# A change to a kernel

A Trainium2 kernel in Tile for eight cores. Each change is traced through the code before it is run; then its result is given, and at the end why.

## The inputs

From the reference program:

~~~python
kernel_name = 'mk_sandwich_d1_jaxref_r8_1efdc5'
~~~

The reference program's inputs, by name, type and shape, before any split over the cores:

~~~text
L0_attn_in_sequence_bwc: bfloat16 [2, 2048, 128]
L0_attn_projection_1nck: bfloat16 [1, 16, 128, 8]
L0_attn_halves: bfloat16 [16, 28]
L0_attn_diagonals_nk: bfloat16 [16, 8]
L0_attn_mixer_w: bfloat16 [128, 128]
L0_attn_mixer_b: bfloat16 [128]
L0_ffn_gate_w: bfloat16 [8, 128]
L0_ffn_beta: bfloat16 [8]
L0_ffn_gate_proj_w: bfloat16 [8, 128, 256]
L0_ffn_up_proj_w: bfloat16 [8, 128, 256]
L0_ffn_down_proj_w: bfloat16 [8, 256, 128]
L0_ffn_shared_gate_w: bfloat16 [1, 128, 256]
L0_ffn_shared_up_w: bfloat16 [1, 128, 256]
L0_ffn_shared_down_w: bfloat16 [1, 256, 128]
~~~

## The kernel

This version passes the check below.

~~~python
from contextlib import ExitStack
import ml_dtypes
import numpy as np
import concourse.bass as bass
from concourse import mybir
from concourse.libnrt import PhysicalAddress, get_dma_mask_from_physical
from concourse.replica_groups import logical_to_physical_core_id
A = mybir.AluOpType
F = mybir.ActivationFunctionType
X = mybir.AxisListType.X
bf = mybir.dt.bfloat16
f32 = mybir.dt.float32
E = mybir.EngineType
EPS = 1e-5
KSEL = 3
CHUNKS = ((0,), (1,), (2,), (3,))
NC = len(CHUNKS)
TIE = 1e-6
def input_shard_spec():
    return {"L0_attn_in_sequence_bwc": ("core_a", ("core_b", "hbm"), None)}
def _consts():
    mask = np.kron(np.eye(16), np.ones((8, 8))).astype(np.float32)
    sym = np.zeros((8, 8, 36), np.float32)
    iu, ju = np.triu_indices(8, 1)
    for n, (i, j) in enumerate(zip(iu, ju)):
        sym[i, j, n] = 1
        sym[j, i, n] = 1
    for d in range(8):
        sym[d, d, 28 + d] = 1
    sym = np.tile(sym.reshape(8, 288), (16, 1))
    tie = np.tile(-TIE / 2 * np.arange(8, dtype=np.float32), (128, 1))
    s3 = np.zeros((128, 2), np.float32)
    s3[:, 1] = 1
    s3[1] = (1, -1)
    return np.concatenate([mask, sym, tie, s3], 1).astype(ml_dtypes.bfloat16)
def kernel(tc, ins, outs):
    nc = tc.nc
    x = ins["L0_attn_in_sequence_bwc"]
    out = outs[0]
    c1_d = nc.inline_tensor(_consts(), name="c1")
    V, S, P, T = nc.vector, nc.scalar, nc.gpsimd, nc.tensor
    mm = T.matmul
    with ExitStack() as es:
        sb = es.enter_context(tc.sbuf_pool(name="sb", bufs=1))
        wk = es.enter_context(tc.sbuf_pool(name="wk", bufs=2))
        fw = {
            n: es.enter_context(tc.sbuf_pool(name="f" + n, bufs=b)) for n, b in (("sg", 19), ("hh", 6), ("xet", 8))
        }
        psg = es.enter_context(tc.psum_pool(name="psg", bufs=2))
        psu = es.enter_context(tc.psum_pool(name="psu", bufs=2))
        psm = es.enter_context(tc.psum_pool(name="psm", bufs=2))
        psa = es.enter_context(tc.psum_pool(name="psa", bufs=1))
        es.enter_context(tc.manual_schedule(engines={E.PE, E.DVE, E.Activation, E.SP, E.Pool}))
        def pst(tag, shape, dt=f32):
            pool = {"pg": psg, "pu": psu, "pm": psm, "aa": psa, "ab": psa}[tag]
            return pool.tile(shape, dt, name=tag)
        def sbt(shape, dt, name):
            return sb.tile(shape, dt, name=name)
        def bc(ap, n):
            return ap.rearrange("p (t o) -> p t o", o=1).to_broadcast([128, ap.shape[1], n])
        xs = sbt([128, 4, 128], bf, "xs")
        nc.sync.dma_start(out=xs[:, 0:2], in_=x[0, 0:256].rearrange("(p t) c -> p t c", t=2))
        q = sbt([128, 16, 8], bf, "q")
        nc.sync.dma_start(out=q[:], in_=ins["L0_attn_projection_1nck"][0].rearrange("n c k -> c n k"))
        for i in range(2):
            nc.sync.dma_start(
                out=xs[64 * i : 64 * i + 64, 2:4],
                in_=x[0, 256:512].rearrange("(j a i) c -> i a j c", j=2, i=2)[i],
            )
        c1t = sbt([128, 426], bf, "c1t")
        nc.sync.dma_start(out=c1t[:], in_=c1_d[:, :])
        msk, sym, tie, s3 = c1t[:, 0:128], c1t[:, 128:416], c1t[:, 416:424], c1t[0:3, 424:426]
        hd = sbt([128, 36], bf, "hd")
        hv = ins["L0_attn_halves"][:, :].rearrange("n (o i) -> n o i", o=1).to_broadcast([16, 8, 28])
        dv = ins["L0_attn_diagonals_nk"][:, :].rearrange("n (o i) -> n o i", o=1).to_broadcast([16, 8, 8])
        nc.sync.dma_start(out=hd[:, 0:28], in_=hv)
        nc.sync.dma_start(out=hd[:, 28:36], in_=dv)
        gwt = sbt([128, 8], bf, "gwt")
        nc.sync.dma_start(out=gwt[:], in_=ins["L0_ffn_gate_w"][:, :].rearrange("e c -> c e"))
        wm = sbt([128, 128], bf, "wm")
        nc.sync.dma_start(out=wm[:], in_=ins["L0_attn_mixer_w"][:, :])
        bcol = sbt([128, 1], bf, "bcol")
        nc.sync.dma_start(out=bcol[:], in_=ins["L0_attn_mixer_b"][:].rearrange("(c o) -> c o", o=1))
        betat = sbt([128, 8], bf, "betat")
        nc.sync.dma_start(out=betat[:], in_=ins["L0_ffn_beta"][:].partition_broadcast(128))
        wg = sbt([128, 9, 256], bf, "wg")
        wu = sbt([128, 9, 256], bf, "wu")
        wd = sbt([128, 9, 2, 128], bf, "wd")
        nc.sync.dma_start(out=wg[:, 8], in_=ins["L0_ffn_shared_gate_w"][0])
        nc.sync.dma_start(out=wu[:, 8], in_=ins["L0_ffn_shared_up_w"][0])
        nc.sync.dma_start(out=wd[:, 8], in_=ins["L0_ffn_shared_down_w"][0].rearrange("(p j) h -> p j h", j=2))
        def load_experts(w, name, h):
            e = slice(h * 4, h * 4 + 4)
            pat = "e (p j) h -> p e j h" if w is wd else "e h m -> h e m"
            kw = {"j": 2} if w is wd else {}
            return nc.sync.dma_start(out=w[:, e], in_=ins[f"L0_ffn_{name}_proj_w"][e].rearrange(pat, **kw))
        warm = sbt([128, 128], bf, "warm")
        V.memset(warm[:], 0.5)
        idf = sbt([128, 128], f32, "idf")
        V.memset(idf[:], 0.0)
        P.affine_select(
            out=idf[:], in_=idf[:], compare_op=A.not_equal, fill=1.0, base=0,
            pattern=[[-1, 128]], channel_multiplier=1,
        )
        dum = sbt([128, 2], f32, "dum")
        V.memset(dum[:], 1.0)
        epst = sbt([128, 1], f32, "epst")
        V.memset(epst[:], EPS)
        nhalf = sbt([128, 2], f32, "nhalf")
        V.memset(nhalf[:], -0.5)
        S.activation(dum[:, 0:1], dum[:, 1:2], F.Sqrt)
        pid = nc.vector.partition_id()
        base = (pid // 4) * 4
        idt = sbt([128, 128], bf, "idt")
        V.tensor_copy(idt[:], idf[:])
        idb = idt[:]
        jg = sbt([128, 144], bf, "jg")
        V.tensor_scalar(jg[:, 0:128], idf[:], -1.0 / 128, None, A.add)
        jc = jg[:, 0:128]
        def keep_warm(tile, n):
            for _ in range(n):
                mm(tile, warm[:], warm[:], start=True, stop=True)
        dt0 = pst("ab", [128, 128])
        keep_warm(dt0[:], 18)
        sall = sbt([128, 8, 8], f32, "sall")
        och = [sbt([128, len(ts), 128], bf, f"och{c}") for c, ts in enumerate(CHUNKS)]
        every = [sbt([(128, 64)[c // 2], 8, 1 + c // 2, 128], bf, f"ev{c}") for c in range(NC)]
        cc = es.enter_context(
            tc.collective(
                replica_groups=[list(range(8))], shared_outs=[sall[:]] + [ev[:] for ev in every], sems=1 + NC
            )
        )
        xt = sbt([128, 4, 128], bf, "xt")
        st = sbt([128, 4, 6], f32, "st")
        mv = sbt([128, 4, 2], f32, "mv")
        for h in range(2):
            px = pst("pm", [128, 2, 128], bf)
            for i in range(2):
                T.transpose(px[:, i], xs[:, 2 * h + i], idb)
            if h == 0:
                S.copy(xt[:, 0:2], px[:])
                keep_warm(dt0[:], 5)
                qf = q[:].rearrange("c n k -> c (n k)")
                pq = pst("pu", [128, 128])
                mm(pq[:], jc, qf, start=True, stop=True)
                qhl = sbt([128, 2, 128], bf, "qhl")
                S.copy(qhl[:, 0], pq[:])
                pqt = pst("pu", [128, 128])
                mm(pqt[:], qf, jc, start=True, stop=True)
        S.copy(xt[:, 2:4], px[:])
        m1, v1 = mv[:, :, 0], mv[:, :, 1]
        v1e = sbt([128, 4], f32, "v1e")
        rr1 = sbt([128, 4], f32, "rr1")
        for h in range(2):
            ts = slice(2 * h, 2 * h + 2)
            V.bn_stats(st[:, 2 * h], xs[:, 2 * h])
            if h:
                V.tensor_tensor(qhl[:, 1], pq[:], qhl[:, 0], A.subtract)
            V.bn_stats(st[:, 2 * h + 1], xs[:, 2 * h + 1])
            for t in (2 * h, 2 * h + 1):
                V.bn_aggr(mv[:, t], st[:, t])
            V.tensor_scalar(v1e[:, ts], v1[:, ts], EPS, None, A.add)
            V.reciprocal(rr1[:, ts], v1e[:, ts])
        r1 = sbt([128, 4], f32, "r1")
        sd1 = sbt([128, 4], f32, "sd1")
        for ts in (slice(0, 2), slice(2, 4)):
            S.activation(r1[:, ts], rr1[:, ts], F.Sqrt)
        mp = sbt([128, 8, 36], bf, "mp")
        P.tensor_tensor(
            mp[:],
            sym.rearrange("p (j i) -> p j i", j=8),
            hd[:].rearrange("p (o i) -> p o i", o=1).to_broadcast([128, 8, 36]),
            A.mult,
        )
        pz = [pst("pg", [128, 2, 128]), pst("pg", [128, 1, 128]), pst("aa", [128, 1, 128])]
        zs = sbt([128, 4, 128], bf, "zs")
        for p, ts in zip((pz[:1], pz[1:]), ((0, 1), (2, 3))):
            for k in range(2):
                for t in ts:
                    mm(
                        p[(t - ts[0]) % len(p)][:, t if t < 2 else 0], xt[:, t], qhl[:, k],
                        start=(k == 0 and t != 1), stop=(k == 1 and t != 0),
                    )
        V.tensor_tensor(zs[:, 0:2], pz[0][:], bc(r1[:, 0:2], 128), A.mult)
        S.activation(zs[:, 2], pz[1][:, 0], F.Copy, scale=r1[:, 2:3])
        V.tensor_scalar(zs[:, 3], pz[2][:, 0], r1[:, 3:4], None, A.mult)
        S.activation(sd1[:], v1e[:], F.Sqrt)
        qct = sbt([128, 128], f32, "qct")
        S.copy(qct[:], pqt[:])
        sd3 = sbt([128, 4, 3], bf, "sd3")
        P.tensor_copy(sd3[:, :, 0], sd1[:])
        P.tensor_copy(sd3[:, :, 1], sd3[:, :, 0])
        P.tensor_tensor(sd3[:, :, 2], sd1[:], sd3[:, :, 0], A.subtract)
        keep_warm(dt0[:], 6)
        pt = pst("pm", [128, 128])
        for t in range(4):
            mm(pt[:], zs[:, t], zs[:, t], start=(t == 0), stop=(t == 3))
        keep_warm(dt0[:], 8)
        m8 = sbt([128, 8], f32, "m8")
        V.tensor_reduce(m8[:], mp[:], X, A.add)
        tm = sbt([128, 128], f32, "tm")
        V.tensor_tensor(tm[:], pt[:], msk, A.mult)
        sc = sbt([128, 8], f32, "sc")
        V.tensor_reduce(sc[:], tm[:].rearrange("p (n l) -> p l n", n=16), X, A.add)
        mbd = sbt([128, 16, 8], f32, "mbd")
        P.tensor_tensor(
            mbd[:],
            msk.rearrange("p (n l) -> p n l", n=16),
            m8[:].rearrange("p (o l) -> p o l", o=1).to_broadcast([128, 16, 8]),
            A.mult,
        )
        inc = cc.remote_dma_broadcast_einops(
            sall[:], sc[:], remote_sem=cc.sems[0], repeat="R p f -> S p R f"
        )
        cc.wait_inc(cc.sems[0], inc, acquire=[sall[:]])
        pgc = pst("pu", [128, 8])
        mm(pgc[:], jc, gwt[:], start=True, stop=True)
        S.activation(jg[:, 128:136], pgc[:], F.Copy, scale=0.5)
        V.scalar_tensor_tensor(jg[:, 136:144], pgc[:], 0.5, jg[:, 128:136], A.mult, A.subtract)
        keep_warm(dt0[:], 4)
        e1 = sbt([128, 4], f32, "e1")
        P.tensor_scalar(e1[:], v1e[:], EPS, None, A.mult)
        bt = sbt([128, 8], f32, "bt")
        V.scalar_tensor_tensor(bt[:], betat[:], 0.5, tie, A.mult, A.add)
        pqm = pst("pu", [128, 128])
        mm(pqm[:], mbd[:].rearrange("p n l -> p (n l)"), qct[:], start=True, stop=True)
        keep_warm(dt0[:], 5)
        qmt = sbt([128, 128], f32, "qmt")
        S.copy(qmt[:], pqm[:])
        pw = pst("pu", [128, 136])
        mm(pw[:], wm[:], jg[:, 0:136], start=True, stop=False)
        mm(pw[:, 128:136], wm[:], jg[:, 136:144], start=False, stop=True)
        wma = sbt([128, 136], f32, "wma")
        S.copy(wma[:], pw[:])
        pb = pst("pu", [3, 136])
        s3f = sbt([3, 2], f32, "s3f")
        P.tensor_copy(s3f[:], s3)
        bh = sbt([3, 136], bf, "bh")
        b3c = bcol[:].to_broadcast([128, 3])
        mm(pb[:], b3c, jg[:, 0:136], start=True, stop=False)
        mm(pb[:, 128:136], b3c, jg[:, 136:144], start=False, stop=True)
        keep_warm(dt0[:], 3)
        S.copy(bh[:], pb[:])
        ssum = sbt([128, 8], f32, "ssum")
        ssum_i = V.tensor_reduce(ssum[:], sall[:, bass.ds(base, 4), :].rearrange("p r l -> p l r"), X, A.add)
        for h in range(2):
            for w, name in ((wg, "gate"), (wu, "up"), (wd, "down")):
                tc.add_manual_dep(
                    load_experts(w, name, h).ins,
                    ssum_i.ins.name,
                    mybir.DependencyInfo(mybir.DependencyClass.Sync, mybir.DependencyReason.DATA),
                    reason="exchange first",
                )
        sbd = sbt([128, 16, 8], f32, "sbd")
        V.tensor_tensor(
            sbd[:],
            msk.rearrange("p (n l) -> p n l", n=16),
            ssum[:].rearrange("p (o l) -> p o l", o=1).to_broadcast([128, 16, 8]),
            A.mult,
        )
        bs = sbt([3, 136], f32, "bs")
        V.tensor_scalar(bs[:], bh[:], s3f[:, 1:2], None, A.mult)
        b3 = sbt([3, 136], bf, "b3")
        V.scalar_tensor_tensor(b3[:], pb[:], s3f[:, 0:1], bs[:], A.mult, A.add)
        pv = pst("pm", [128, 136])
        mm(pv[:], sbd[:].rearrange("p n l -> p (n l)"), wma[:], start=True, stop=True)
        vv = sbt([128, 136], f32, "vv")
        S.copy(vv[:], pv[:])
        psd = pst("aa", [3, 4, 128], bf)
        for t in range(4):
            T.transpose(psd[:, t], sd3[:, t], idb)
        keep_warm(dt0[:], 3)
        sdt = sbt([3, 4, 128], bf, "sdt")
        S.copy(sdt[:], psd[:])
        pw2 = pst("pm", [128, 136])
        mm(pw2[:], qmt[:], vv[:], start=True, stop=True)
        keep_warm(dt0[:], 3)
        pu_ = [pst(t, [128, 128]) for t in ("pg", "pu", "aa", "ab")]
        for t in range(4):
            mm(pu_[t][:], sdt[:, t], b3[:, 0:128], start=True, stop=False)
        pxg = pst("pg", [128, 4, 8])
        for t in range(4):
            for k in range(2):
                mm(
                    pxg[:, t], xt[:, t], jg[:, 128 + 8 * k : 136 + 8 * k],
                    start=(t == 0 and k == 0), stop=(t == 3 and k == 1),
                )
        w2 = sbt([128, 2, 136], bf, "w2")
        S.copy(w2[:, 0], pw2[:])
        xg = sbt([128, 4, 8], f32, "xg")
        S.copy(xg[:], pxg[:])
        V.tensor_tensor(w2[:, 1], pw2[:], w2[:, 0], A.subtract)
        pug = pst("pm", [128, 4, 8])
        for k in range(2):
            for t in range(4):
                mm(pu_[t][:], xt[:, t], w2[:, k, 0:128], start=False, stop=(k == 1))
        for t in range(4):
            for k in range(2):
                mm(pug[:, t], xt[:, t], w2[:, k, 128:136], start=(t == 0 and k == 0), stop=False)
        for t in range(4):
            mm(pug[:, t], sdt[:, t], b3[:, 128:136], start=False, stop=(t == 3))
        dt1 = pst("pu", [128, 128])
        keep_warm(dt1[:], 38)
        ss = sbt([128, 4], f32, "ss")
        c2 = sbt([128, 4], f32, "c2")
        def square(t):
            ja = wk.tile([128, 128], f32, name="ja")
            S.activation(ja[:], pu_[t][:], F.Square, accum_out=ss[:, t : t + 1])
        def cov(t):
            jb = wk.tile([128, 128], f32, name="jb")
            V.scalar_tensor_tensor(
                jb[:], pu_[t][:], 1.0 / 64, xs[:, t], A.mult, A.mult, accum_out=c2[:, t : t + 1]
            )
        for f, ts in ((square, (0, 1)), (cov, (2, 3)), (square, (2, 3)), (cov, (0, 1))):
            for t in ts:
                f(t)
        t4 = {n: sbt([128, 4], f32, n) for n in ("a4", "ra", "g1", "g2", "p4", "v3", "rv", "r2", "r3")}
        r4s = {n: sbt([128, 4, 8], f32, n) for n in ("lg", "lh", "lr", "lb", "mx", "sel", "th")}
        r2, r3 = t4["r2"], t4["r3"]
        y1 = sbt([128, 4, 128], f32, "y1")
        x2 = sbt([128, 4, 128], bf, "x2")
        def make_y1(t):
            V.scalar_tensor_tensor(y1[:, t], pu_[t][:], r2[:, t : t + 1], xs[:, t], A.mult, A.add)
        V.scalar_tensor_tensor(t4["a4"][:], ss[:], 1.0 / 128, e1[:], A.mult, A.add)
        V.reciprocal(t4["ra"][:], t4["a4"][:])
        S.activation(r2[:], t4["ra"][:], F.Sqrt)
        V.scalar_tensor_tensor(t4["g1"][:], ss[:], 1.0 / 128, t4["ra"][:], A.mult, A.mult)
        V.tensor_tensor(t4["g2"][:], t4["g1"][:], v1e[:], A.add)
        V.tensor_tensor(t4["p4"][:], c2[:], r2[:], A.mult)
        V.tensor_tensor(r4s["lh"][:], pug[:], bc(r2[:], 8), A.mult)
        V.tensor_tensor(t4["v3"][:], t4["p4"][:], t4["g2"][:], A.add)
        V.tensor_tensor(r4s["lg"][:], r4s["lh"][:], xg[:], A.add)
        V.reciprocal(t4["rv"][:], t4["v3"][:])
        S.activation(r3[:], t4["rv"][:], F.Sqrt)
        S.activation(dum[:, 0:1], dum[:, 1:2], F.Silu)
        def make_x2(eng, t):
            eng.tensor_scalar(x2[:, t], y1[:, t], m1[:, t : t + 1], r3[:, t : t + 1], A.subtract, A.mult)
        xb = [None] * NC
        def make_xb(c):
            ts = CHUNKS[c]
            pxt = pst("pm", [128, len(ts), 128], bf)
            for i, t in enumerate(ts):
                T.transpose(pxt[:, i], x2[:, t], idb)
            if c == 0:
                keep_warm(dt1[:], 9)
            xb[c] = sbt([128, len(ts), 128], bf, f"xb{c}")
            (V.tensor_copy if c < 2 else S.copy)(xb[c][:], pxt[:])
        cw = sbt([128, 4, 8], bf, "cw")
        make_y1(0)
        make_x2(V, 0)
        V.tensor_tensor(r4s["lr"][:], r4s["lg"][:], bc(r3[:], 8), A.mult)
        S.activation(r4s["th"][:], r4s["lr"][:], F.Tanh)
        make_y1(1)
        make_x2(P, 1)
        V.tensor_tensor(
            r4s["lb"][:], r4s["lr"][:], bt[:].rearrange("p (o e) -> p o e", o=1).to_broadcast([128, 4, 8]), A.add
        )
        make_xb(0)
        for t in range(4):
            V.max(r4s["mx"][:, t], r4s["lb"][:, t])
        V.tensor_tensor(r4s["sel"][:], r4s["lb"][:], r4s["mx"][:, :, 1:2].to_broadcast([128, 4, 8]), A.is_ge)
        V.scalar_tensor_tensor(cw[:], r4s["th"][:], 1.0, r4s["sel"][:], A.add, A.mult)
        split = (((8,), (0, 1), (2, 3), (4, 5), (6, 7)), ((8, 0), (1, 2), (3, 4), (5, 6), (7,)))
        steps = [(c, es_) for c in range(NC) for es_ in split[c // 2]]
        NS = len(steps)
        first = {c: min(n for n in range(NS) if steps[n][0] == c) for c in range(NC)}
        last = {c: max(n for n in range(NS) if steps[n][0] == c) for c in range(NC)}
        sgs, pus, xes, hhs = {}, {}, {}, {}
        acc = [None] * NC
        ct = sbt([8, 4, 128], bf, "ct")
        cbc = sbt([128, 8, 4, 128], bf, "cbc")
        def new(n, tile):
            c, es_ = steps[n]
            w = len(es_) * 2 * len(CHUNKS[c]) * 128
            return tile[:, 0:w].rearrange("p (k j t q) -> p k j t q", k=len(es_), j=2, t=len(CHUNKS[c]))
        def project(n, tag, w, rhs):
            pt_ = new(n, pst(tag, [128, 512]))
            for k, e in enumerate(steps[n][1]):
                for j in range(2):
                    mm(pt_[:, k, j], w[:, e, j::2], rhs[k], start=True, stop=True)
            return pt_
        def gate(n):
            c, es_ = steps[n]
            pg = project(n, "pg", wg, [xb[c][:]] * len(es_))
            sgs[n] = new(n, fw["sg"].tile([128, 512], bf, name="sg"))
            S.activation(sgs[n], pg, F.Silu)
        def up(n):
            pus[n] = project(n, "pm" if n > 8 and n % 3 == 0 else "pu", wu, xes[n])
        def hidden(n):
            hhs[n] = new(n, fw["hh"].tile([128, 512], bf, name="hh"))
            V.tensor_tensor(hhs[n], sgs[n], pus[n], A.mult)
        def by_pe(n):
            return 0 < n <= KSEL
        def scaled(n):
            c, es_ = steps[n]
            t0, nt = CHUNKS[c][0], len(CHUNKS[c])
            xes[n] = [xb[c][:]] * len(es_)
            routed = [e for e in es_ if e != 8]
            if not routed:
                return
            e0, ne = routed[0], len(routed)
            xet = fw["xet"].tile([128, ne, nt, 128], bf, name="xet")
            xin = xb[c][:].rearrange("p (o t) q -> p o t q", o=1).to_broadcast([128, ne, nt, 128])
            if by_pe(n) or n == first[1] + 1:
                ps = pst("pm", [128, ne, nt, 128])
                for k, e in enumerate(routed):
                    mm(
                        ps[:, k], idt[0:8, e : e + 1].to_broadcast([8, 128]), ct[:, t0 : t0 + nt],
                        start=True, stop=True,
                    )
            if by_pe(n):
                V.tensor_tensor(xet[:], ps[:], xin, A.mult)
            else:
                if n == first[1] + 1:
                    S.copy(cbc[:, e0 : e0 + ne, t0 : t0 + nt], ps[:])
                P.tensor_tensor(xet[:], xin, cbc[:, e0 : e0 + ne, t0 : t0 + nt], A.mult)
            for k, e in enumerate(es_):
                if e != 8:
                    xes[n][k] = xet[:, e - e0]
        def spread(e, ts):
            nc.sync.dma_start(
                out=cbc[:, e, ts],
                in_=ct[e : e + 1, ts].rearrange("o (z t) q -> o z t q", z=1).to_broadcast(
                    [1, 128, ts.stop - ts.start, 128]
                ),
            )
        def down(n):
            c, es_ = steps[n]
            if n == first[c]:
                acc[c] = pst(("aa", "ab")[c % 2], [128, len(CHUNKS[c]), 128])
            for i in range(len(CHUNKS[c])):
                for k, e in enumerate(es_):
                    for j in range(2):
                        mm(
                            acc[c][:, i],
                            hhs[n][:, k, j, i],
                            wd[:, e, j],
                            start=(n == first[c] and i == 0 and k == 0 and j == 0),
                            stop=(n == last[c] and i == len(CHUNKS[c]) - 1 and k == len(es_) - 1 and j == 1),
                        )
        s4 = sbt([128, 4, 6], f32, "s4")
        v4 = sbt([128, 4, 2], f32, "v4")
        fc = sbt([128, 4, 128], f32, "fc")
        r4 = sbt([128, 4], f32, "r4")
        nm = sbt([128, 4], f32, "nm")
        ve = sbt([128, 4], f32, "ve")
        def norm(c, part):
            t = CHUNKS[c][0]
            col = slice(t, t + 1)
            if part == 0:
                V.bn_stats(s4[:, t], acc[c][:, 0])
            elif part == 1:
                V.bn_aggr(v4[:, t], s4[:, t])
            elif part == 2:
                V.tensor_scalar(ve[:, col], v4[:, t, 1:2], EPS, None, A.add)
                P.tensor_tensor(r4[:, col], ve[:, col], nhalf[:, 0:1], A.pow)
            elif part == 3:
                V.scalar_tensor_tensor(nm[:, col], v4[:, t, 0:1], -1.0, r4[:, col], A.mult, A.mult)
                S.activation(fc[:, t], acc[c][:, 0], F.Identity, bias=nm[:, col], scale=r4[:, col])
            if part == 4:
                V.tensor_tensor(och[c][:, 0], fc[:, t], y1[:, t], A.add)
        out8 = out[:, :, :].rearrange("b (r n) h -> (b r) n h", r=4)
        def store(c):
            if c < 2:
                o = out8[:, 0:256].rearrange("r (p t) h -> p r t h", t=2)[:, :, c : c + 1]
            else:
                o = out8[:, 128 * c : 128 * c + 128].rearrange("r (a i) h -> a r i h", i=2)
            nc.sync.dma_start(out=o, in_=every[c][:])
        def send(c):
            sem = cc.sems[1 + c]
            for arm in tc.SwitchCoreId([E.Pool, E.SP], n=128):
                r = arm.logical % 8
                phys = [
                    logical_to_physical_core_id(arm.logical - r + k, arm.node_id_4, trn_type="TRN2") for k in range(8)
                ]
                masks = [get_dma_mask_from_physical(p, phys[0]) for p in phys]
                home = PhysicalAddress.from_phys(phys[0], node_id=arm.node_id_4)
                if c < 2:
                    pairs = [
                        (every[c][:, r].rearrange("p t h -> p (t h)"), och[c][:].rearrange("p t h -> p (t h)"))
                    ]
                else:
                    pairs = [(every[c][:, r, i], och[c][64 * i : 64 * i + 64, 0]) for i in range(2)]
                for dst, src in pairs:
                    cc.remote_dma(
                        dst, src, remote_sem=sem, pid=home.pnc, routing_id=home.rid, dma_engine_mask=masks[r]
                    )
                if r == 0:
                    total = sum(bin(m).count("1") for m in masks) * len(pairs)
                    cc.wait_inc(sem, total, acquire=[every[c][:]])
                    store(c)
        def lead(n):
            return 5 if n < 6 else 4 if n < 10 else 3
        scaled(0)
        gate(0)
        up(0)
        gate(1)
        pc = pst("pm", [8, 4, 128], bf)
        for t in range(4):
            T.transpose(pc[:, t], cw[:, t], idb)
        make_y1(2)
        make_x2(P, 2)
        make_y1(3)
        gate(2)
        V.tensor_scalar(ct[:, 0], pc[:, 0], 0.5, None, A.mult)
        hidden(0)
        V.tensor_scalar(ct[:, 1:4], pc[:, 1:4], 0.5, None, A.mult)
        scaled(1)
        gate(3)
        gate(4)
        for e in (6, 7):
            spread(e, slice(0, 1))
        for e in (2, 3, 4, 5, 6, 7, 0, 1):
            spread(e, slice(1 if e > 1 else 2, 4))
        make_xb(1)
        gates, xets = 4, 1
        for n in range(NS):
            if n == 4:
                make_xb(2)
            if n == 9:
                make_xb(3)
            if n == 1:
                make_x2(P, 3)
            for k in range(xets + 1, min(n + (2 if n < 2 else 4), NS - 1) + 1):
                if n >= 2 or by_pe(k):
                    scaled(k)
                    xets = k
            for c in range(2):
                if n == last[c] + 2:
                    norm(c, 0)
                if n == last[c] + 3:
                    norm(c, 2)
                if n == last[c] + 4:
                    norm(c, 3)
                if n == last[c] + 5:
                    norm(c, 4)
                    send(c)
            if n == last[2] + 2:
                for part in range(3):
                    norm(2, part)
            if n == last[2] + 3:
                norm(2, 3)
                S.activation(dum[:, 0:1], dum[:, 1:2], F.Sqrt)
            if n + 1 < NS:
                up(n + 1)
                hidden(n + 1)
            for c in range(2):
                if n == last[c] + 2:
                    norm(c, 1)
            if n == last[2] + 4:
                norm(2, 4)
                send(2)
            if n >= 1:
                down(n - 1)
            while gates < min(n + lead(n), NS - 1):
                gates += 1
                gate(gates)
        down(NS - 1)
        c = NC - 1
        norm(c, 0)
        norm(c, 1)
        S.activation(r4[:, 3:4], v4[:, 3, 1:2], F.Sqrt, bias=epst[:])
        V.tensor_scalar(fc[:, 3], acc[c][:, 0], v4[:, 3, 0:1], None, A.subtract)
        V.reciprocal(r4[:, 3:4], r4[:, 3:4])
        V.scalar_tensor_tensor(och[c][:, 0], fc[:, 3], r4[:, 3:4], y1[:, 3], A.mult, A.add)
        send(c)
~~~

## The check

Each version is built for the chip and then run in the instruction-level simulator with its race detector on. The run must end, and the outputs must be finite and agree with the reference within bounds. A version can fail by a data race, a semaphore race, a deadlock, NaN or inf, wrong values, a read of memory that it has not written, or a refusal by the build. The simulator fills memory that was never written with NaN and refuses most reads of bytes that still belong to an earlier tile. Tile gives a tile its slot at its first write; tiles of one tag take their slots in the order in which the code first writes them, while other ready work may be reordered; a deadlock over slots is found when the kernel is built.

## Change 1, to the kernel above

~~~diff
--- before.py
+++ after.py
@@ -122,6 +122,8 @@
                 mm(tile, warm[:], warm[:], start=True, stop=True)
         dt0 = pst("ab", [128, 128])
         keep_warm(dt0[:], 18)
+        cw = sbt([128, 4, 128], bf, "cw")
+        P.memset(cw[:], 0.0)
         sall = sbt([128, 8, 8], f32, "sall")
         och = [sbt([128, len(ts), 128], bf, f"och{c}") for c, ts in enumerate(CHUNKS)]
         every = [sbt([(128, 64)[c // 2], 8, 1 + c // 2, 128], bf, f"ev{c}") for c in range(NC)]
@@ -217,7 +219,11 @@
         mm(pgc[:], jc, gwt[:], start=True, stop=True)
         S.activation(jg[:, 128:136], pgc[:], F.Copy, scale=0.5)
         V.scalar_tensor_tensor(jg[:, 136:144], pgc[:], 0.5, jg[:, 128:136], A.mult, A.subtract)
-        keep_warm(dt0[:], 4)
+        psd = pst("aa", [3, 4, 128], bf)
+        for t in range(4):
+            T.transpose(psd[:, t], sd3[:, t], idb)
+        sdt = sbt([3, 4, 128], bf, "sdt")
+        S.copy(sdt[:], psd[:])
         e1 = sbt([128, 4], f32, "e1")
         P.tensor_scalar(e1[:], v1e[:], EPS, None, A.mult)
         bt = sbt([128, 8], f32, "bt")
@@ -266,41 +272,34 @@
         mm(pv[:], sbd[:].rearrange("p n l -> p (n l)"), wma[:], start=True, stop=True)
         vv = sbt([128, 136], f32, "vv")
         S.copy(vv[:], pv[:])
-        psd = pst("aa", [3, 4, 128], bf)
-        for t in range(4):
-            T.transpose(psd[:, t], sd3[:, t], idb)
-        keep_warm(dt0[:], 3)
-        sdt = sbt([3, 4, 128], bf, "sdt")
-        S.copy(sdt[:], psd[:])
+        keep_warm(dt0[:], 8)
         pw2 = pst("pm", [128, 136])
         mm(pw2[:], qmt[:], vv[:], start=True, stop=True)
+        pu_ = [pst(t, [128, 128]) for t in ("pg", "pu", "aa", "ab")]
+        for t in range(4):
+            mm(pu_[t][:], sdt[:, t], b3[:, 0:128], start=True, stop=False)
         keep_warm(dt0[:], 3)
-        pu_ = [pst(t, [128, 128]) for t in ("pg", "pu", "aa", "ab")]
-        for t in range(4):
-            mm(pu_[t][:], sdt[:, t], b3[:, 0:128], start=True, stop=False)
-        pxg = pst("pg", [128, 4, 8])
+        w2 = sbt([128, 2, 136], bf, "w2")
+        S.copy(w2[:, 0], pw2[:])
+        V.tensor_tensor(w2[:, 1], pw2[:], w2[:, 0], A.subtract)
+        pug = pst("pm", [128, 4, 8])
+        for k in range(2):
+            for t in range(4):
+                mm(pu_[t][:], xt[:, t], w2[:, k, 0:128], start=False, stop=(k == 1))
+        for t in range(4):
+            for k in range(2):
+                mm(pug[:, t], xt[:, t], w2[:, k, 128:136], start=(t == 0 and k == 0), stop=False)
+        for t in range(4):
+            mm(pug[:, t], sdt[:, t], b3[:, 128:136], start=False, stop=(t == 3))
+        pxg = pst("pm", [128, 4, 8])
         for t in range(4):
             for k in range(2):
                 mm(
                     pxg[:, t], xt[:, t], jg[:, 128 + 8 * k : 136 + 8 * k],
                     start=(t == 0 and k == 0), stop=(t == 3 and k == 1),
                 )
-        w2 = sbt([128, 2, 136], bf, "w2")
-        S.copy(w2[:, 0], pw2[:])
-        xg = sbt([128, 4, 8], f32, "xg")
-        S.copy(xg[:], pxg[:])
-        V.tensor_tensor(w2[:, 1], pw2[:], w2[:, 0], A.subtract)
-        pug = pst("pm", [128, 4, 8])
-        for k in range(2):
-            for t in range(4):
-                mm(pu_[t][:], xt[:, t], w2[:, k, 0:128], start=False, stop=(k == 1))
-        for t in range(4):
-            for k in range(2):
-                mm(pug[:, t], xt[:, t], w2[:, k, 128:136], start=(t == 0 and k == 0), stop=False)
-        for t in range(4):
-            mm(pug[:, t], sdt[:, t], b3[:, 128:136], start=False, stop=(t == 3))
         dt1 = pst("pu", [128, 128])
-        keep_warm(dt1[:], 38)
+        keep_warm(dt1[:], 34)
         ss = sbt([128, 4], f32, "ss")
         c2 = sbt([128, 4], f32, "c2")
         def square(t):
@@ -314,6 +313,8 @@
         for f, ts in ((square, (0, 1)), (cov, (2, 3)), (square, (2, 3)), (cov, (0, 1))):
             for t in ts:
                 f(t)
+        xg = sbt([128, 4, 8], f32, "xg")
+        S.copy(xg[:], pxg[:])
         t4 = {n: sbt([128, 4], f32, n) for n in ("a4", "ra", "g1", "g2", "p4", "v3", "rv", "r2", "r3")}
         r4s = {n: sbt([128, 4, 8], f32, n) for n in ("lg", "lh", "lr", "lb", "mx", "sel", "th")}
         r2, r3 = t4["r2"], t4["r3"]
@@ -342,10 +343,9 @@
             for i, t in enumerate(ts):
                 T.transpose(pxt[:, i], x2[:, t], idb)
             if c == 0:
-                keep_warm(dt1[:], 9)
+                keep_warm(dt1[:], 7)
             xb[c] = sbt([128, len(ts), 128], bf, f"xb{c}")
             (V.tensor_copy if c < 2 else S.copy)(xb[c][:], pxt[:])
-        cw = sbt([128, 4, 8], bf, "cw")
         make_y1(0)
         make_x2(V, 0)
         V.tensor_tensor(r4s["lr"][:], r4s["lg"][:], bc(r3[:], 8), A.mult)
@@ -359,7 +359,7 @@
         for t in range(4):
             V.max(r4s["mx"][:, t], r4s["lb"][:, t])
         V.tensor_tensor(r4s["sel"][:], r4s["lb"][:], r4s["mx"][:, :, 1:2].to_broadcast([128, 4, 8]), A.is_ge)
-        V.scalar_tensor_tensor(cw[:], r4s["th"][:], 1.0, r4s["sel"][:], A.add, A.mult)
+        V.scalar_tensor_tensor(cw[:, :, 0:8], r4s["th"][:], 1.0, r4s["sel"][:], A.add, A.mult)
         split = (((8,), (0, 1), (2, 3), (4, 5), (6, 7)), ((8, 0), (1, 2), (3, 4), (5, 6), (7,)))
         steps = [(c, es_) for c in range(NC) for es_ in split[c // 2]]
         NS = len(steps)
@@ -367,7 +367,7 @@
         last = {c: max(n for n in range(NS) if steps[n][0] == c) for c in range(NC)}
         sgs, pus, xes, hhs = {}, {}, {}, {}
         acc = [None] * NC
-        ct = sbt([8, 4, 128], bf, "ct")
+        ct = sbt([128, 4, 128], bf, "ct")
         cbc = sbt([128, 8, 4, 128], bf, "cbc")
         def new(n, tile):
             c, es_ = steps[n]
@@ -405,7 +405,7 @@
                 ps = pst("pm", [128, ne, nt, 128])
                 for k, e in enumerate(routed):
                     mm(
-                        ps[:, k], idt[0:8, e : e + 1].to_broadcast([8, 128]), ct[:, t0 : t0 + nt],
+                        ps[:, k], idt[:, e : e + 1].to_broadcast([128, 128]), ct[:, t0 : t0 + nt],
                         start=True, stop=True,
                     )
             if by_pe(n):
@@ -495,7 +495,7 @@
         gate(0)
         up(0)
         gate(1)
-        pc = pst("pm", [8, 4, 128], bf)
+        pc = pst("pm", [128, 4, 128], bf)
         for t in range(4):
             T.transpose(pc[:, t], cw[:, t], idb)
         make_y1(2)
@@ -538,15 +538,14 @@
             if n == last[2] + 2:
                 for part in range(3):
                     norm(2, part)
-            if n == last[2] + 3:
-                norm(2, 3)
-                S.activation(dum[:, 0:1], dum[:, 1:2], F.Sqrt)
             if n + 1 < NS:
                 up(n + 1)
                 hidden(n + 1)
             for c in range(2):
                 if n == last[c] + 2:
                     norm(c, 1)
+            if n == last[2] + 3:
+                norm(2, 3)
             if n == last[2] + 4:
                 norm(2, 4)
                 send(2)
@@ -555,6 +554,8 @@
             while gates < min(n + lead(n), NS - 1):
                 gates += 1
                 gate(gates)
+                if gates == NS - 1:
+                    S.activation(dum[:, 0:1], dum[:, 1:2], F.Sqrt)
         down(NS - 1)
         c = NC - 1
         norm(c, 0)
~~~

### Trace

1. Hunks in the diff's order.
- `cw` becomes `[128, 4, 128]` bf, allocated early, with `P.memset(cw[:], 0.0)`.
- After `pgc`, `keep_warm(dt0[:], 4)` gives way to `psd` (tag `aa`), four transposes, and `sdt` with its copy.
- After `vv`, the old `psd` block goes and `keep_warm(dt0[:], 8)` comes. The `pu_` tiles (tags `pg`, `pu`, `aa`, `ab`) and their first matmuls move above the remaining `keep_warm(dt0[:], 3)`. `w2` and `pug` move up, and `pxg` moves from tag `pg` to `pm`, after `pug`.
- `keep_warm(dt1[:], 38)` becomes 34, and 9 becomes 7.
- The `xg` copy moves below the square/cov calls.
- The `cw` write narrows to `cw[:, :, 0:8]`. `ct` and `pc` grow to 128 partitions, and the spreading matmul contracts over 128 rows.
- `norm(2, 3)` moves below `up`/`hidden`, and the Sqrt preload moves to the last gate.

2. `cw` and the memset. The columns 8 to 127 are read by `T.transpose(pc[:, t], cw[:, t], idb)`. The memset writes all 512 columns on GpSimd, and the later Vector write covers columns 0 to 7 of each t. Tile records the WAW between them, so every transposed byte is written. An SBUF memset is a legal GpSimd operation.

3. `pc` and `ct`. `pc` is 4 × 128 × 2 B = 1024 B per partition, inside one 2 KiB bank. `ct[:, 0]` and `ct[:, 1:4]` are both written from `pc` on all 128 partitions. Rows 8 to 127 are exact zeros. The stationary `idt[:, e : e + 1].to_broadcast([128, 128])` is 1 in row e only, so the product is row e of `ct`, as with eight rows. `spread` still reads `ct[e : e + 1, ts]`. Values are unchanged. The added SBUF is about 1 KiB less 64 B for `cw`; `ct` has the same free size.

4. `psd` moved up. Are its inputs written? `sd3` columns 0, 1 and 2 are written by the three `P.` instructions above `pt`. Tag `aa` has one slot, last held by `pz[2]`, whose last reader is `V.tensor_scalar(zs[:, 3], pz[2][:, 0], ...)`, traced earlier and waiting on nothing from `psd`. The ScalarE copy into `sdt` follows `jg[:, 128:136]` and needs only those transposes. Then `pu_[2]` takes `aa` after that copy. This place is sound.

5. Tag `pm`, two slots, in first-write order: px0 (slot 0), px1 (1), `pt` (0), `pv` (1), `pw2` (0), `pug` (1), `pxg` (0), then `pxt` and `pc`. `pxg` waits for the readers of `pw2`, namely `S.copy(w2[:, 0], pw2[:])` and the Vector subtract, both before it and not dependent on it. `pug` is last read into `lh`, which precedes `make_y1(0)`. `pxg` is read by the moved `S.copy(xg[:], pxg[:])`, ahead of the first `lg` use. No cycle appears in this tag.

6. Tag `pg`, two slots: `pz[0]`, `pz[1]`, `pu_[0]`, then gate(0) in the slot of `pz[1]`, and gate(1) after `make_y1(0)`. Tag `pu`: `pq`, `pqt`, `pgc`, `pqm`, `pw`, `pb`, `pu_[1]`, `dt1`. `pu_[1]` waits for `wma`'s copy, and `dt1` waits for `b3`, which reads `pb`. Both readers stand before, and `pu_`'s own first matmul needs `b3` anyway.

7. Tag `ab`. The pool is `psa` with `bufs=1`, so one slot, held by `dt0 = pst("ab", [128, 128])` from its first write at `keep_warm(dt0[:], 18)`. The next tile of the tag is `pu_[3]`. The question is whether every access of `dt0` precedes its first write. In the new order the TensorE code runs: `keep_warm(dt0[:], 8)`; `mm(pw2[:], ...)`; `mm(pu_[0])`, `mm(pu_[1])`, `mm(pu_[2])`, `mm(pu_[3])`; then `keep_warm(dt0[:], 3)`. Formerly those three warm matmuls stood above `pu_ = [...]`, so `dt0` was finished.

8. By hand at t = 0, 1, 2: slots in `pg`, `pu` and `aa` become free as in steps 4 and 6. At t = 3, `mm(pu_[3][:], sdt[:, 3], ...)` is the first write and needs the `ab` slot. The release of `dt0` depends on all its accessors, including the three matmuls after it. Those matmuls are on the same engine and later in the code.

9. Could the scheduler place the three warm matmuls ahead? They read only `warm` and would be ready. But the kernel enters `tc.manual_schedule(engines={E.PE, E.DVE, E.Activation, E.SP, E.Pool})`, and PE is in that set, which by its name keeps the written order. The implementation of that call is not printed, and this is the uncertain point. Under written order, `pu_[3]` waits for a release which waits for an instruction behind `pu_[3]`: a closed cycle. A second slot does not exist, and `dt0` is never allocated anew, so no other line opens the cycle.

10. Remaining places. `norm(2, 3)` after `hidden(n + 1)` still follows parts 0 to 2 of one iteration earlier and precedes `norm(2, 4)`. The Sqrt activation after the last `gate` writes `dum[:, 0:1]`, a scratch column. `F.Identity` in `norm` needs no special set: the Trainium skill's ScalarE activation page puts cheap functions such as copy and identity in every set. Fewer `dt1` matmuls change no value.

11. Weighing. Arithmetic, shapes and the moved reads hold; the riskiest value change, the zero padding of `cw`, is closed by the memset. The one fault is the single `ab` slot, demanded by `pu_[3]` before the last use of `dt0` on the same ordered engine. The build is expected to find a slot deadlock. It passes only if TensorE's warm matmuls may be hoisted.

Verdict before the run: it deadlocks (chance of passing: 15 in 100).

### Result

The version deadlocked.

~~~text
concourse.bass_interp.DeadlockException: Deadlock detected!
Tile ab_365 (needed by I-369, InstMatmult from kernel.py::280) is waiting for a slot of tag 'ab' (without tag= or offset=, a tile's tag is its name) of pool 'psa' (bufs=1); all of that tag's slots are held by ab_168.
If the tiles on a line above must be live at the same time, raise bufs= for their tag or give some of them another tag.
Core 0, ins I-370, InstMatmult from kernel.py::122 deadlocked waiting for instruction I-369, InstMatmult from kernel.py::280 to start in instruction I-370
Core 0, ins I-371, InstMatmult from kernel.py::122 deadlocked waiting for instruction I-370, InstMatmult from kernel.py::122 to start in instruction I-371
Core 0, ins I-372, InstMatmult from kernel.py::122 deadlocked waiting for instruction I-371, InstMatmult from kernel.py::122 to start in instruction I-372
Core 0, ins I-377, InstMatmult from kernel.py::288 deadlocked waiting for instruction I-372, InstMatmult from kernel.py::122 to start in instruction I-377
Core 0, ins I-378, InstMatmult from kernel.py::288 deadlocked waiting for instruction I-377, InstMatmult from kernel.py::288 to start in instruction I-378
Core 0, ins I-379, InstMatmult from kernel.py::288 deadlocked waiting for instruction I-378, InstMatmult from kernel.py::288 to start in instruction I-379
Core 0, ins I-380, InstMatmult from kernel.py::288 deadlocked waiting for instruction I-369, InstMatmult from kernel.py::280 to start in instruction I-380
Core 0, ins I-381, InstMatmult from kernel.py::288 deadlocked waiting for instruction I-377, InstMatmult from kernels/tile_own_7
~~~

## Trying a fix

Steps 7 to 9 found it: `ab_365` is `pu_[3]`, first written by I-369; `ab_168` is `dt0`, whose last users I-370 to I-372 are `keep_warm(dt0[:], 3)`. Those matmuls need another tile. Taking `dt1` early keeps the new order of `pu_`.

~~~diff
--- before.py
+++ after.py
@@ -279,5 +279,6 @@
         for t in range(4):
             mm(pu_[t][:], sdt[:, t], b3[:, 0:128], start=True, stop=False)
-        keep_warm(dt0[:], 3)
+        dt1 = pst("pu", [128, 128])
+        keep_warm(dt1[:], 3)
         w2 = sbt([128, 2, 136], bf, "w2")
         S.copy(w2[:, 0], pw2[:])
@@ -299,5 +300,4 @@
                     start=(t == 0 and k == 0), stop=(t == 3 and k == 1),
                 )
-        dt1 = pst("pu", [128, 128])
         keep_warm(dt1[:], 34)
         ss = sbt([128, 4], f32, "ss")
~~~

`dt0` now ends at `keep_warm(dt0[:], 8)`, ahead of `pu_[3]`. `dt1` stays the eighth tile of tag `pu`, after `pu_[1]`, and takes the slot of `pb`, whose readers `bh` and `b3` need nothing from it. No bank is added. The moved `pxg`, the padded `cw` and the late `norm(2, 3)` have not been run past this deadlock, so a hidden second fault is the remaining risk; by hand none appears. Chance of passing: 88 in 100.

The patched version passed the check.

The run confirms that the build gets past the slot wait and that the check passes; the patched version was not run on a chip. The patch cures the fault for the check. It keeps three warm matmuls after the `pu_` writes, and their wait for the readers of `pb` is no new order, because `pu_` already needs `b3`, which follows `bh`. No part of the change is given up. No run tested its other hunks alone.

## Why change 1 failed

A slot is released only after the last accessor of its tile, and Tile gives the next tile of that tag the slot at its first write. The code and the build's message together show this for the one slot of `ab`. In the passing kernel every `keep_warm(dt0[:], ...)` stood above the `pu_` line, so no use of the earlier tile was left behind the write that asked for its slot.

On a chip. The build stops while the instructions are being ordered, so no program exists and nothing reaches a chip.

The trace in hindsight. The forecast before the run was right, and by the right cause. Steps 7 and 8 decided it, and they hold.

Step 9 rested on a guess: that `manual_schedule` "by its name keeps the written order", with its implementation not printed. The message settles that doubt for these matmuls, since the first warm matmul behind the `pu_` loop waits for the last matmul of the loop to start. The patched version keeps the other places that steps 2 to 6 and 10 cleared, and `dt1` keeps its place behind `pu_[1]` in the `pu` order of step 6. Its run supports them together for the simulator, not each one alone.

To carry over. When a first write to a tile of a `bufs=1` tag moves above other code under `manual_schedule`, check that no use of the tag's earlier tile now stands below it on the same engine; filler matmuls count as uses.
